# A change to a kernel

A Trainium2 kernel in Tile for eight cores. Each change is traced through the code before it is run; then its result is given, and at the end why.

## The inputs

From the reference program:

~~~python
kernel_name = 'mk_vit_tower_d1_tok_img768_r4_1faef9'
~~~

The reference program's inputs, by name, type and shape, before any split over the cores:

~~~text
x: bfloat16 [64, 12, 224, 224]
L0_tok_channel_weights: bfloat16 [12, 192]
L0_attn_Wq: bfloat16 [192, 192]
L0_attn_bq: bfloat16 [192]
L0_attn_Wk: bfloat16 [192, 192]
L0_attn_bk: bfloat16 [192]
L0_attn_Wv: bfloat16 [192, 192]
L0_attn_bv: bfloat16 [192]
L0_ffn_w_router: bfloat16 [4, 192]
L0_ffn_gamma1: bfloat16 [192]
L0_ffn_beta1: bfloat16 [192]
L0_ffn_w1: bfloat16 [1344, 192]
L0_ffn_b1: bfloat16 [1344]
L0_ffn_w2: bfloat16 [384, 960]
L0_ffn_b2: bfloat16 [384]
~~~

## The kernel

This version passes the check below.

~~~python
import numpy as np
import ml_dtypes
import concourse.bass as bass
from concourse import mybir
from concourse.kernels.custom_comms.mesh import tile_mesh_allgather_device
BF = mybir.dt.bfloat16
F32 = mybir.dt.float32
F32R = mybir.dt.float32r
AF = mybir.ActivationFunctionType
ALU = mybir.AluOpType
AX = mybir.AxisListType
NB = 8
GROUPS = [(0, 2), (2, 8)]
GB = 6
UNITS = [(0, 1), (1, 1), (2, 2), (4, 2), (6, 2)]
SB = 2
T = 98
NT = 196
D = 192
E = 4
M_E = [24, 48, 96, 192]
XF = 6 * 896
def input_shard_spec():
    return {"x": (("core_a", "core_b", "hbm"), None, None, None)}
def _consts():
    parts = {}
    wsel = np.zeros((128, 28))
    for p in range(112):
        wsel[p, (p // 56) * 14 + (p % 56) // 4] = 1
    jm = np.zeros((128, 14))
    for p in range(112):
        jm[p, p // 8] = 1
    segm = np.zeros((128, GB, 128))
    seg8 = np.zeros((128, GB, 8))
    for b in range(GB):
        segm[32, b, 31] = 1
        for e in range(E):
            for s in range(e + 1):
                segm[b * E + e, b, 32 * s:32 * s + 26] = 1
            seg8[b * E + e, b, :M_E[e] // 24] = 1
    segd = np.zeros((128, 2, 4))
    for d in range(D):
        segd[d % 96, d // 96, 0 if d < 24 else 1 if d < 48 else 2 if d < 96 else 3] = 1
    wpos = np.zeros((128, 128))
    wpos[:12, 0:12] = np.eye(12)
    wpos[:12, 32:44] = np.eye(12)
    bpos = np.zeros((128, 128))
    bpos[0, 24] = bpos[0, 56] = 1
    bcast = np.zeros((128, 128))
    for g in range(4):
        bcast[32 * g + 16, 32 * g:32 * g + 32] = 1
    cmask = np.zeros((128, 1))
    cmask[32:57] = 1
    for n, a in (("ident", np.eye(128)), ("wsel", wsel), ("jm", jm), ("segm", segm), ("seg8", seg8),
                 ("segd", segd), ("wpos", wpos), ("bpos", bpos), ("cmask", cmask), ("bcast", bcast), ("e16", np.eye(128)[16] * (np.arange(128) < 1)[:, None])):
        parts[n] = a.reshape(128, -1)
    offs, o = {}, 0
    for n, a in parts.items():
        offs[n] = (o, a.shape[1])
        o += a.shape[1]
    return np.concatenate(list(parts.values()), 1).astype(ml_dtypes.bfloat16), offs
def kernel(tc, ins, outs):
    nc = tc.nc
    V, S, G, PE = nc.vector, nc.scalar, nc.gpsimd, nc.tensor
    mm = PE.matmul
    out = outs[0]
    ins = {k: v[tuple([slice(None)] * len(v.shape))] for k, v in ins.items()}
    out = out[:, :, :]
    x = ins["x"]
    cdata, offs = _consts()
    cdram = nc.inline_tensor(cdata, name="kconsts")
    idram = nc.inline_tensor(np.eye(128, dtype=np.float32), name="kident32")
    with (
        tc.sbuf_pool(name="w", bufs=1) as wp,
        tc.sbuf_pool(name="xp", bufs=4) as xp,
        tc.sbuf_pool(name="sb", bufs=2) as sb,
        tc.sbuf_pool(name="grp", bufs=3) as gp,
        tc.sbuf_pool(name="one", bufs=1) as one,
        tc.psum_pool(name="ps", bufs=4) as ps,
        tc.psum_pool(name="psS", bufs=4) as psS,
    ):
        cst = wp.tile([128, cdata.shape[1]], BF, name="cst")
        nc.sync.dma_start(out=cst[:], in_=cdram[:, :])
        def C(n):
            o, w = offs[n]
            return cst[:, o:o + w]
        e16 = C("e16")[0:1, :]
        ident, wsel, jm, wpos, bpos = C("ident"), C("wsel"), C("jm"), C("wpos"), C("bpos")
        segm = C("segm").rearrange("p (b f) -> p b f", b=GB)
        seg8 = C("seg8").rearrange("p (b f) -> p b f", b=GB)
        segd = C("segd").rearrange("p (c f) -> p c f", c=2)
        id32 = wp.tile([128, 128], F32, name="id32")
        dma = nc.sync.dma_start
        xts = []
        def load_x(b):
            xt = xp.tile([128, XF + 64], BF, name="xt")
            V.memset(xt[0:112, XF:XF + 64], 0.0)
            dma(out=xt[0:112, 0:XF].rearrange("p (g f) -> p g f", g=6),
                in_=x[b].rearrange("(g c) (h r) w -> (c h) g (r w)", g=6, c=2, r=4))
            xts.append(xt)
        wch = wp.tile([12, D], BF, name="wch")
        dma(out=wch[:], in_=ins["L0_tok_channel_weights"][:, :])
        dma(out=id32[:], in_=idram[:, :])
        wq = wp.tile([96, 2, D + 1], BF, name="wq")
        dma(out=wq[:, :, 0:D], in_=ins["L0_attn_Wq"].rearrange("(a p) d -> p a d", p=96))
        wk = wp.tile([96, 2, D], BF, name="wk")
        dma(out=wk[:], in_=ins["L0_attn_Wk"].rearrange("(a p) d -> p a d", p=96))
        dma(out=wq[:, :, D], in_=ins["L0_attn_bq"].rearrange("(a p) -> p a", p=96))
        load_x(0)
        wv = wp.tile([96, 2, D], BF, name="wv")
        dma(out=wv[:], in_=ins["L0_attn_Wv"].rearrange("(a p) d -> p a d", p=96))
        bvr = wp.tile([1, D], BF, name="bvr")
        dma(out=bvr[:], in_=ins["L0_attn_bv"].unsqueeze(0))
        wr = wp.tile([4, D], BF, name="wr")
        dma(out=wr[:], in_=ins["L0_ffn_w_router"][:, :])
        load_x(1)
        alls = [wp.tile([128, 8, SB * 2 * D], BF, name=f"all{i}") for i in range(2)]
        tmpw = alls[0][:].rearrange("p a f -> p (a f)")
        w1 = tmpw[0:96, 0:2688].rearrange("p (a d) -> p a d", a=14)
        w2 = alls[1][:].rearrange("p a f -> p (a f)")[0:96, 0:3840].rearrange("p (a d) -> p a d", a=4)
        b1r = tmpw[96:97, 0:1344]
        dma(out=w1, in_=ins["L0_ffn_w1"].rearrange("(a p) d -> p a d", p=96))
        dma(out=b1r, in_=ins["L0_ffn_b1"].unsqueeze(0))
        gcol = wp.tile([96, 2], BF, name="gcol")
        dma(out=gcol[:], in_=ins["L0_ffn_gamma1"].rearrange("(a p) -> p a", p=96))
        bcol = wp.tile([96, 2], BF, name="bcol")
        dma(out=bcol[:], in_=ins["L0_ffn_beta1"].rearrange("(a p) -> p a", p=96))
        load_x(2)
        w2a = wp.tile([128, 3, D], BF, name="w2a")
        b2r = wp.tile([1, 2 * D], BF, name="b2r")
        dma(out=b2r[:], in_=ins["L0_ffn_b2"].unsqueeze(0))
        load_x(3)
        dma(out=w2, in_=ins["L0_ffn_w2"].rearrange("(a p) d -> p a d", p=96))
        for b in range(4, NB):
            load_x(b)
        idr = wp.tile([128, 128], F32R, name="idr")
        V.tensor_copy(idr[:], id32[:])
        bcr = wp.tile([128, 128], F32R, name="bcr")
        V.tensor_copy(bcr[:], C("bcast"))
        jmr = wp.tile([112, 14], F32R, name="jmr")
        V.tensor_copy(jmr[:], jm[0:112, :])
        G2 = wp.tile([128, 25], F32R, name="G2")
        IG = wp.tile([128, 24], F32R, name="IG")
        WR = wp.tile([128, 4], F32R, name="WR")
        WB = wp.tile([128, D], F32R, name="WB")
        WBT = wp.tile([96, 2, 128], F32, name="WBT")
        G.memset(G2[:].bitcast(F32), 0.0)
        G.memset(IG[:].bitcast(F32), 0.0)
        V.tensor_copy(IG[0:12, 0:12], id32[0:12, 0:12])
        cm = wp.tile([128, 1], F32, name="cm")
        V.tensor_copy(cm[:], C("cmask"))
        def mean_of(src, n, name):
            m = wp.tile([n, 1], F32, name=name)
            V.tensor_reduce(m[:], src, AX.X, ALU.add)
            V.tensor_scalar(m[:], m[:], 1.0 / D, None, ALU.mult)
            return m
        wcm = mean_of(wch[:], 12, "wcm")
        wcf = wp.tile([12, D], F32, name="wcf")
        V.tensor_scalar(wcf[:], wch[:], wcm[:], None, ALU.subtract)
        wcT = wp.tile([97, 2, 128], F32, name="wcT")
        wcS = wp.tile([96, 2, 128], F32, name="wcS")
        G.memset(wcT[:], 0.0)
        G.memset(wcT[96:97, 1, 32:33], 1.0)
        G.memset(wcS[:], 0.0)
        A = wp.tile([97, 2, D], F32, name="A")
        Mq = wp.tile([128, 128], F32R, name="Mq")
        G.memset(Mq[:].bitcast(F32), 0.0)
        def prep_att():
            p = ps.tile([128, 512], F32, name="p")
            for db in range(2):
                PE.transpose(p[0:96, db * 12:db * 12 + 12], wcf[:, 96 * db:96 * db + 96], id32[0:12, 0:12])
            pw_ = p[0:96, 0:24].rearrange("p (a d) -> p a d", a=2)
            V.tensor_copy(wcT[0:96, :, 0:12], pw_)
            V.tensor_copy(wcS[:, :, 12:24], pw_)
            V.tensor_copy(wcS[:, :, 44:56], pw_)
            yield
            p = ps.tile([128, 512], F32, name="p")
            for db in range(2):
                mm(p[0:12, 0:12], lhsT=wcT[0:96, db, 0:12], rhs=wcT[0:96, db, 0:12], start=db == 0, stop=db == 1)
            V.tensor_scalar(IG[0:12, 12:24], p[0:12, 0:12], 1.0 / D, None, ALU.mult)
            p = ps.tile([128, 512], F32, name="p")
            for db in range(2):
                n = 96 + db
                for eb in range(2):
                    mm(p[0:n, db * D:(db + 1) * D], lhsT=wq[:, eb, 96 * db:96 * db + n], rhs=wk[:, eb, :],
                       start=eb == 0, stop=eb == 1)
                S.activation(A[0:n, db, :], p[0:n, db * D:(db + 1) * D], AF.Copy, scale=float(D) ** -0.5)
            yield
            p = ps.tile([128, 512], F32, name="p")
            for d2 in range(2):
                for db in range(2):
                    K = 96 + db
                    mm(p[0:96, 64 * d2:64 * d2 + 33], lhsT=A[0:K, db, 96 * d2:96 * d2 + 96], rhs=wcT[0:K, db, 0:33],
                       start=db == 0, stop=db == 1)
            B1 = wp.tile([96, 2, 33], F32, name="B1")
            V.tensor_copy(B1[:], p[0:96, 0:128].rearrange("p (a d) -> p a d", a=2)[:, :, 0:33])
            yield
            p = ps.tile([128, 512], F32, name="p")
            for d2 in range(2):
                mm(p[0:33, 0:12], lhsT=B1[:, d2, :], rhs=wcT[0:96, d2, 0:12], start=d2 == 0, stop=d2 == 1)
            V.tensor_copy(Mq[0:33, 0:12], p[0:33, 0:12])
            yield
        def prep_tok():
            wvT = wp.tile([96, 2, D], F32, name="wvT")
            p = ps.tile([128, 1024], BF, name="pb", tag="p")
            pv_ = p[0:96, 0:2 * D].rearrange("p (a d) -> p a d", a=2)
            for db in range(2):
                for eb in range(2):
                    PE.transpose(pv_[:, db, 96 * eb:96 * eb + 96], wv[:, eb, 96 * db:96 * db + 96], ident[0:96, 0:96])
            V.tensor_copy(wvT[:], pv_)
            yield
            wrT = wp.tile([96, 2, 4], F32, name="wrT")
            p = ps.tile([128, 1024], BF, name="pb", tag="p")
            for db in range(2):
                PE.transpose(p[0:96, db * 4:db * 4 + 4], wr[:, 96 * db:96 * db + 96], ident[0:4, 0:4])
            V.tensor_copy(wrT[:], p[0:96, 0:8].rearrange("p (a d) -> p a d", a=2))
            yield
            p = ps.tile([128, 512], F32, name="p")
            mm(p[:, 0:D], lhsT=wpos[0:12, :], rhs=wch[:], start=True, stop=False)
            mm(p[:, 0:D], lhsT=bpos[0:1, :], rhs=bvr[:], start=False, stop=False)
            for db in range(2):
                mm(p[:, 0:D], lhsT=wcS[:, db, :], rhs=wvT[:, db, :], start=False, stop=db == 1)
            wbm = mean_of(p[:, 0:D], 128, "wbm")
            V.tensor_tensor(wbm[:], wbm[:], cm[:], ALU.mult)
            WBf = wp.tile([128, D], F32, name="WBf")
            V.tensor_scalar(WBf[:], p[:, 0:D], wbm[:], None, ALU.subtract)
            G.tensor_copy(WB[:], WBf[:])
            yield
            p = ps.tile([128, 512], F32, name="p")
            for db in range(2):
                PE.transpose(p[0:96, db * 128:db * 128 + 128], WBf[:, 96 * db:96 * db + 96], id32[:])
            S.copy(WBT[:], p[0:96, 0:256].rearrange("p (a d) -> p a d", a=2))
            yield
            p = ps.tile([128, 512], F32, name="p")
            for db in range(2):
                mm(p[0:25, 0:25], lhsT=WBT[:, db, 32:57], rhs=WBT[:, db, 32:57], start=db == 0, stop=db == 1)
            V.tensor_scalar(G2[0:25, :], p[0:25, 0:25], 1.0 / D, None, ALU.mult)
            p = ps.tile([128, 512], F32, name="p")
            for db in range(2):
                mm(p[:, 0:4], lhsT=WBT[:, db, :], rhs=wrT[:, db, :], start=db == 0, stop=db == 1)
            V.tensor_scalar(WR[:], p[:, 0:4], cm[:], None, ALU.mult)
            yield
        NF = 768 + 768 + D
        w1T = wp.tile([97, 2, NF], BF, name="w1T")
        w1e = wp.tile([128, NF + 128], BF, name="w1e")
        w2T = wp.tile([128, 6, D], BF, name="w2T")
        LS = wp.tile([97, 2, 4, 32], F32, name="LS")
        LSh = wp.tile([97, 2, 4, 32], BF, name="LSh")
        LSl = wp.tile([97, 2, 4, 32], BF, name="LSl")
        def prep_ffn():
            gf = wp.tile([96, 2], F32, name="gf")
            bf_ = wp.tile([96, 2], F32, name="bf_")
            sgf = wp.tile([96, 2, 4], F32, name="sgf")
            G.tensor_copy(gf[:], gcol[:])
            G.tensor_copy(bf_[:], bcol[:])
            G.memset(LS[:], 0.0)
            G.memset(LS[96:97, 1, 0, 25:26], 1.0)
            G.memset(w1T[:, :, 768:1536], 0.0)
            G.tensor_tensor(sgf[:], segd[0:96], gf[:].unsqueeze(2).broadcast_to([96, 2, 4]), ALU.mult)
            for db in range(2):
                G.tensor_tensor(LS[0:96, db, :, 0:25], WBT[:, db, 32:57].unsqueeze(1).broadcast_to([96, 4, 25]),
                                sgf[:, db].unsqueeze(2).broadcast_to([96, 4, 25]), ALU.mult)
            G.tensor_tensor(LS[0:96, :, :, 25], segd[0:96], bf_[:].unsqueeze(2).broadcast_to([96, 2, 4]), ALU.mult)
            G.tensor_copy(LSh[:], LS[:])
            G.tensor_tensor(LSl[:], LS[:], LSh[:], ALU.subtract)
            def put(dst_rows, db, src):
                V.tensor_copy(w1T[dst_rows, db, 0:768], src[:, 0:768])
                for q in range(2):
                    d = w1T[dst_rows, db, 768 + 384 * q:1152 + 384 * q].rearrange("p (h r) -> p h r", r=32)[:, :, 0:16]
                    f = src[:, 768 + 192 * q:960 + 192 * q].rearrange("p (h r) -> p h r", r=16)
                    if q == 0:
                        S.activation(d, f, AF.Copy, scale=0.25)
                    else:
                        S.copy(d, f)
                V.tensor_copy(w1T[dst_rows, db, 1536:NF], src[:, 1152:1344])
            put(slice(96, 97), 1, b1r)
            yield
            for db in range(2):
                p = psS.tile([128, 1024], BF, name="pw1", tag="sp")
                for k in range(8):
                    PE.transpose(p[0:96, 96 * k:96 * k + 96], w1[:, k, 96 * db:96 * db + 96], ident[0:96, 0:96])
                V.tensor_copy(w1T[0:96, db, 0:768], p[0:96, 0:768])
                yield
                p = psS.tile([128, 1024], BF, name="pw1", tag="sp")
                for k in range(6):
                    PE.transpose(p[0:96, 96 * k:96 * k + 96], w1[:, 8 + k, 96 * db:96 * db + 96], ident[0:96, 0:96])
                for q in range(2):
                    d = w1T[0:96, db, 768 + 384 * q:1152 + 384 * q].rearrange("p (h r) -> p h r", r=32)[:, :, 0:16]
                    f = p[0:96, 192 * q:192 + 192 * q].rearrange("p (h r) -> p h r", r=16)
                    S.activation(d, f, AF.Copy, scale=0.25 if q == 0 else 1.0)
                V.tensor_copy(w1T[0:96, db, 1536:NF], p[0:96, 384:576])
                yield
            for c in range(4):
                p = ps.tile([128, 512], F32, name="p")
                for db in range(2):
                    K = 96 + db
                    for ls in (LSh, LSl):
                        mm(p[:, 0:432], lhsT=ls[0:K, db].rearrange("p s k -> p (s k)"), rhs=w1T[0:K, db, 432 * c:432 * c + 432],
                           start=db == 0 and ls is LSh, stop=db == 1 and ls is LSl)
                (V.tensor_copy if c % 2 else S.copy)(w1e[:, 432 * c:432 * c + 432], p[:, 0:432])
                yield
            V.tensor_tensor(w1e[:, 1152:1536].rearrange("p (h r) -> p h r", r=32)[:, :, 16],
                            w1e[:, 1152:1536].rearrange("p (h r) -> p h r", r=32)[:, :, 16],
                            ident[:, 31:32].broadcast_to([128, 12]), ALU.add)
            for m in range(3):
                p = ps.tile([128, 512], F32, name="p")
                pw = p[:, 0:2 * D].rearrange("p (m d) -> p m d", m=2)
                for k in range(2):
                    c0 = (2 * m + k) * 128
                    for ob in range(2):
                        for h in range(2):
                            mm(pw[:, k, 96 * ob:96 * ob + 96], lhsT=w2[:, 2 * h + ob, c0:c0 + 128],
                               rhs=ident[0:96, 0:96], start=h == 0, stop=h == 1)
                V.tensor_copy(w2T[:, 2 * m:2 * m + 2, :], pw)
                yield
            w2h = alls[1][:].rearrange("p a f -> p (a f)")[0:96, 3840:5376].rearrange("p (a j g r) -> p a j g r", a=4, j=3, g=4)
            G.memset(w2h, 0.0)
            for a in range(4):
                G.tensor_copy(w2h[:, a, :, :, 0:16], w2[:, a, 768:960].rearrange("p (j g r) -> p j g r", j=3, g=4))
            for j in range(3):
                p = ps.tile([128, 512], F32, name="p")
                for ob in range(2):
                    for h in range(2):
                        mm(p[:, 96 * ob:96 * ob + 96], lhsT=w2h[:, 2 * h + ob, j].rearrange("p g r -> p (g r)"),
                           rhs=ident[0:96, 0:96], start=h == 0, stop=h == 1 and j != 0)
                    if j == 0:
                        for h in range(2):
                            mm(p[:, 96 * ob:96 * ob + 96], lhsT=e16, rhs=b2r[:, D * h + 96 * ob:D * h + 96 * ob + 96],
                               start=False, stop=h == 1)
                V.tensor_copy(w2a[:, j, :], p[:, 0:D])
                yield
        def keep(shape, dt, name, n, val=0.0):
            ts = [one.tile(shape, dt, name=f"{name}{i}") for i in range(n)]
            for t in ts:
                V.memset(t[:] if dt != F32R else t[:].bitcast(F32), val)
            return ts
        pTs = keep([128, 2 * NT], F32R, "pT", 2)
        zsAs = keep([T, 4, 128], F32R, "zsA", 2)
        for t in zsAs:
            G.memset(t[:, :, 32:33].bitcast(F32), 1.0)
        nmWs = keep([T, 4, 128], F32R, "nmW", 2)
        X2s = keep([T, 4, 128], F32R, "X2", 2)
        for t in X2s:
            G.memset(t[:, :, 24:25].bitcast(F32), 1.0)
        X3s = keep([T, 4, 4, 32], F32R, "X3", 2)
        for t in X3s:
            G.memset(t[:, :, :, 25:26].bitcast(F32), 1.0)
            G.memset(t[:, :, 0, 31:32].bitcast(F32), 1.0)
        X12Ts = one.tile([128, NB * NT], F32R, name="X12T")
        X3Ts = one.tile([128, NB * NT], BF, name="X3T")
        nmx = keep([T, 2, 3, 128], BF, "nmx", 2)
        vas = keep([T, 2, 12, 32], BF, "va", 3)
        for t in vas:
            G.memset(t[:, :, :, 16:17], 1.0)
        pws = keep([T, 2, 128], F32, "pw", 2)
        selTs = keep([128, NT], BF, "selT", 2)
        for t in selTs:
            G.memset(t[32:33], 1.0)
        gslTs = keep([128, NT], BF, "gslT", 2)
        lgs = one.tile([T, 2, NB, E], F32, name="lg")
        snds = [one.tile([128, SB, 2, D], BF, name=f"snd{i}") for i in range(2)]
        for t in snds:
            G.memset(t[96:128], 0.0)
        eps1 = one.tile([T, 1], F32, name="eps1")
        V.memset(eps1[:], 1e-5)
        eps2 = one.tile([T, 1], F32, name="eps2")
        V.memset(eps2[:], 1e-11)
        def P3(n=2, w=NT, parts=128, name="p"):
            if name in ("zTp_", "up_", "mp_", "x2p_", "x12p_", "x3p_"):
                t = psS.tile([128, 512], F32, name=name, tag="sp")
            else:
                t = ps.tile([128, 512], F32, name=name, tag="p")
            return t[0:parts, 0:n * w].rearrange("p (a w) -> p a w", a=n)
        def P3b(n=2, w=NT, parts=128, name="pb"):
            t = ps.tile([128, 1024], BF, name=name, tag="p")
            return t[0:parts, 0:n * w].rearrange("p (a w) -> p a w", a=n)
        def stage_a(k):
            b0, n = UNITS[k]
            n2 = 2 * n
            W = n * NT
            pT = pTs[k % 2]
            for ii in range(n):
                xt = xts[b0 + ii]
                o1 = ps.tile([128, 512], F32, name="o1_", tag="p")
                for g in range(6):
                    i = 0
                    for r in range(4):
                        for hf in range(2):
                            o = g * 896 + r * 224 + hf
                            mm(o1[:, g * 28:g * 28 + 28],
                               lhsT=xt[0:112, o:o + 256:2],
                               rhs=wsel[0:112, :], start=i == 0, stop=i == 7)
                            i += 1
                o1s = sb.tile([112, 14, 12], F32R, name="o1s")
                S.copy(o1s[:], o1[0:112, 0:168].rearrange("p (c i) -> p i c", c=12))
                yield
                o2 = P3(1, NT, 12, name="o2_")
                for i in range(14):
                    mm(o2[:, 0, 14 * i:14 * i + 14], lhsT=o1s[:, i, :], rhs=jmr[:], start=True, stop=True)
                S.copy(pT[0:12, ii * NT:ii * NT + NT], o2[:, 0, :])
                yield
            while k >= 2 and k - 2 not in done_u:
                yield
            pq = P3(n2, 24, T, name="pq_")
            for u in range(n2):
                mm(pq[:, u, :], lhsT=pT[:, u * T:u * T + T], rhs=IG[:], start=True, stop=True)
            X2 = X2s[k % 2]
            zsA = zsAs[k % 2]
            pd = sb.tile([T, n2, 12], F32, name="pd")
            rs = sb.tile([T, n2], F32, name="rs")
            V.tensor_copy(X2[:, 0:n2, 0:12], pq[:, :, 0:12])
            V.tensor_tensor(pd[:], pq[:, :, 12:24], X2[:, 0:n2, 0:12], ALU.mult)
            V.tensor_reduce(rs[:], pd[:], AX.X, ALU.add)
            S.activation(rs[:], rs[:], AF.Ln, bias=eps1[:])
            S.activation(rs[:], rs[:], AF.Exp, scale=-0.5)
            yield
            V.tensor_tensor(zsA[:, 0:n2, 0:12], X2[:, 0:n2, 0:12], rs[:].unsqueeze(2).broadcast_to([T, n2, 12]), ALU.mult)
            zTp = P3(n2, T, 128, name="zTp_")
            for u in range(n2):
                mm(zTp[:, u, :], lhsT=zsA[:, u, :], rhs=idr[0:T, 0:T], start=True, stop=True)
            zsT = sb.tile([128, 2 * NT], F32R, name="zsT")
            S.copy(zsT[:, 0:W], zTp.rearrange("p u t -> p (u t)"))
            yield
            up = P3(n, NT, 128, name="up_")
            mm(up.rearrange("p a t -> p (a t)"), lhsT=Mq[:], rhs=zsT[:, 0:W], start=True, stop=True)
            U = sb.tile([128, 2 * NT], F32R, name="U")
            S.copy(U[:, 0:W], up.rearrange("p a t -> p (a t)"))
            yield
            nmW = nmWs[k % 2]
            for ii in range(n):
                s1 = psS.tile([128, 512], F32, name="s1_", tag="sp")
                sv = s1[0:T, 0:2 * NT].rearrange("p (u t) -> p u t", u=2)
                for u in range(2):
                    mm(sv[:, u, :], lhsT=U[:, ii * NT + u * T:ii * NT + u * T + T], rhs=zsT[:, ii * NT:ii * NT + NT],
                       start=True, stop=True)
                V.tensor_reduce(nmW[:, 2 * ii:2 * ii + 2, 32], sv, AX.X, ALU.max, negate=True)
            yield
            mp = P3(n2, T, 128, name="mp_")
            for u in range(n2):
                mm(mp[:, u, :], lhsT=nmW[:, u, :], rhs=idr[0:T, 0:T], start=True, stop=True)
            S.copy(U[32:33, 0:W], mp[32:33].rearrange("p u t -> p (u t)"))
            yield
            pt = sb.tile([T, 2, 2 * NT], F32R, name="pt")
            for ii in range(n):
                s1t = psS.tile([128, 512], F32, name="s1t_", tag="sp")
                for u in range(2):
                    mm(s1t[0:T, u * NT:u * NT + NT], lhsT=zsT[:, ii * NT + u * T:ii * NT + u * T + T],
                       rhs=U[:, ii * NT:ii * NT + NT], start=True, stop=True)
                S.activation(pt[:, ii], s1t[0:T, 0:2 * NT], AF.Exp)
            yield
            ob = P3(n2, 34, T, name="ob_")
            for ii in range(n):
                for u in range(2):
                    for kh in range(2):
                        mm(ob[:, 2 * ii + u, :], lhsT=pt[:, ii, kh * NT + u * T:kh * NT + u * T + T],
                           rhs=zsA[:, 2 * ii + kh, 0:34], start=kh == 0, stop=kh == 1)
            rc = sb.tile([T, n2], F32, name="rc")
            V.reciprocal(rc[:], ob[:, :, 32])
            V.tensor_tensor(X2[:, 0:n2, 12:24], ob[:, :, 0:12], rc[:].unsqueeze(2).broadcast_to([T, n2, 12]), ALU.mult)
            yield
            x2p = P3(n2, T, 128, name="x2p_")
            for u in range(n2):
                mm(x2p[:, u, :], lhsT=X2[:, u, :], rhs=idr[0:T, 0:T], start=True, stop=True)
            X2T = sb.tile([128, 2 * NT], F32R, name="X2T")
            S.copy(X2T[:, 0:W], x2p.rearrange("p u t -> p (u t)"))
            yield
            q2 = P3(n2, 26, T, name="q2_")
            for u in range(n2):
                mm(q2[:, u, 0:25], lhsT=X2T[:, u * T:u * T + T], rhs=G2[:], start=True, stop=True)
            qd = sb.tile([T, n2, 25], F32, name="qd")
            w = sb.tile([T, 2, n2], F32, name="vw")
            var = sb.tile([T, n2], F32, name="var")
            V.tensor_tensor(qd[:], q2[:, :, 0:25], X2[:, 0:n2, 0:25], ALU.mult)
            V.tensor_reduce(var[:], qd[:], AX.X, ALU.add)
            S.activation(w[:, 0], var[:], AF.Ln, bias=eps1[:])
            S.activation(w[:, 1], var[:], AF.Ln, scale=1.0 + 1e-6, bias=eps2[:])
            S.activation(w[:], w[:], AF.Exp, scale=-0.5)
            yield
            X3 = X3s[k % 2]
            V.tensor_tensor(X2[:, 0:n2, 32:57], X2[:, 0:n2, 0:25], w[:, 0].unsqueeze(2).broadcast_to([T, n2, 25]), ALU.mult)
            for u in range(n2):
                G.tensor_tensor(X3[:, u, :, 0:25], X2[:, u, 0:25].unsqueeze(1).broadcast_to([T, 4, 25]),
                                w[:, 1, u:u + 1].unsqueeze(2).broadcast_to([T, 4, 25]), ALU.mult)
            x12p = P3(n2, T, 128, name="x12p_")
            for u in range(n2):
                mm(x12p[:, u, :], lhsT=X2[:, u, :], rhs=idr[0:T, 0:T], start=True, stop=True)
            X12T = X12Ts[:, b0 * NT:(b0 + n) * NT]
            S.copy(X12T, x12p.rearrange("p u t -> p (u t)"))
            yield
            lp = P3(n2, E, T, name="lp_")
            for u in range(n2):
                mm(lp[:, u, :], lhsT=X12T[:, u * T:u * T + T], rhs=WR[:], start=True, stop=True)
            V.tensor_copy(lgs[:, :, b0:b0 + n, :].rearrange("p u b e -> p b u e"),
                          lp.rearrange("p (b u) e -> p b u e", b=n))
            done_a.update(range(b0, b0 + n))
            yield
            x3p = P3(n2, T, 128, name="x3p_")
            for u in range(n2):
                mm(x3p[:, u, :], lhsT=X3[:, u].rearrange("p s k -> p (s k)"), rhs=idr[0:T, 0:T], start=True, stop=True)
            S.copy(X3Ts[:, b0 * NT:(b0 + n) * NT], x3p.rearrange("p u t -> p (u t)"))
            G.memset(X2[:, :, 32:57].bitcast(F32), 0.0)
            done_x.update(range(b0, b0 + n))
            done_u.add(k)
            yield
        done_u = set()
        done_x = set()
        done_a, done_b = set(), set()
        def route(g):
            b0, b1 = GROUPS[g]
            nb = b1 - b0
            while not all(b in done_a for b in range(b0, b1)):
                yield
            lg = lgs[:, :, b0:b1, :]
            n = 2 * nb
            mx = sb.tile([T, n], F32, name="rmx")
            mxv = mx[:].rearrange("p (u b) -> p u b", u=2)
            mxb = mxv.unsqueeze(3).broadcast_to([T, 2, nb, E])
            V.tensor_reduce(mxv, lg, AX.X, ALU.max)
            ex = sb.tile([T, 2, nb, E], F32, name="rex")
            V.tensor_tensor(ex[:], lg, mxb, ALU.subtract)
            S.activation(ex[:], ex[:], AF.Exp)
            V.tensor_reduce(mxv, ex[:], AX.X, ALU.add)
            V.reciprocal(mx[:], mx[:])
            pw = pws[g]
            V.tensor_tensor(pw[:, :, 0:nb * E].rearrange("p u (b e) -> p u b e", b=nb), ex[:], mxb, ALU.mult)
            yield
            R = nb * E
            tp = P3(2, T, 128, name="tp_")
            for u in range(2):
                PE.transpose(tp[:, u, :], pw[:, u, :], id32[0:T, 0:T])
            prow = sb.tile([R, NT], F32, name="prow")
            wa = sb.tile([R, NT + 6], F32, name="wa")
            V.memset(wa[:, NT:NT + 6], 2.0)
            V.tensor_copy(prow[:].rearrange("p (u t) -> p u t", u=2), tp[0:R])
            V.tensor_copy(wa[:, 0:NT], prow[:])
            for k in range(13):
                m8 = sb.tile([R, 8], F32, name="m8")
                V.max(out=m8[:], in_=wa[:])
                V.match_replace(out=wa[:], in_to_replace=m8[:], in_values=wa[:], imm_value=-1.0)
                yield
            V.tensor_scalar(selTs[g][0:R, :], wa[:, 0:NT], 0.0, None, ALU.is_lt)
            G.tensor_tensor(gslTs[g][0:R, :], prow[:], selTs[g][0:R, :], ALU.mult)
            done_r.add(g)
            yield
        hms, done_r = {}, set()
        def grp(b):
            g = 0 if b < GROUPS[0][1] else 1
            return g, b - GROUPS[g][0]
        yTs = [one.tile([128, NT], BF, name=f"yT{b}") for b in range(NB)]
        qks, qas, pts = {}, {}, {}
        lns_ = one.tile([128, 3, NT], F32, name="lns")
        raw_ = {0: one.tile([128, 2, NT], F32R, name="raw0"), 2: one.tile([128, 1, NT], F32R, name="raw2")}
        def mixed(b):
            gi, bi = grp(b)
            cp = P3(1, NT, 128, name="cp_")
            mm(cp[:, 0, :], lhsT=segm[:, bi, :], rhs=selTs[gi][:], start=True, stop=True)
            V.tensor_tensor(yTs[b][:], X3Ts[:, b * NT:b * NT + NT], cp[:, 0, :], ALU.mult)
            yield
        def pre(b):
            yT = yTs[b]
            qk = qks[b] = gp.tile([128, 6, NT], BF, name="qk")
            for m in range(3):
                p = P3(2, NT, 128, name="qk_")
                for k in range(2):
                    f = 768 + (2 * m + k) * 128
                    mm(p[:, k, :], lhsT=w1e[:, f:f + 128], rhs=yT[:], start=True, stop=True)
                S.copy(qk[:, 2 * m:2 * m + 2, :], p)
                yield
            vp = P3(2, D, T, name="vp_")
            for u in range(2):
                mm(vp[:, u, :], lhsT=yT[:, u * T:u * T + T], rhs=w1e[:, 1536:1728], start=True, stop=True)
            S.copy(vas[b % 3][:, :, :, 0:16], vp.rearrange("p u (h r) -> p u h r", h=12))
            yield
        def hidden(g):
            b0, b1 = GROUPS[g]
            for b in range(b0, b1):
                if (b - b0) % 4 == 0:
                    ht = xp.tile([128, XF + 64], BF, name="hmt", tag="xt")
                hm = hms[b] = ht[:, ((b - b0) % 4) * 6 * NT:((b - b0) % 4 + 1) * 6 * NT].rearrange("p (m t) -> p m t", m=6)
                for m in range(3):
                    p = P3(2, NT, 128, name="hm_")
                    for k in range(2):
                        mm(p[:, k, :], lhsT=w1e[:, (2 * m + k) * 128:(2 * m + k + 1) * 128], rhs=yTs[b][:],
                           start=True, stop=True)
                    S.activation(hm[:, 2 * m:2 * m + 2, :], p, AF.Gelu)
                    yield
        def score_step(b, i):
            qk, nx = qks[b], nmx[b % 2]
            j, gpair = i // 2, i % 2
            sps = [psS.tile([128, 512], F32, name="sp", tag="sp") for _ in range(2)]
            def m(u):
                for gg in range(2):
                    r = 32 * (2 * gpair + gg)
                    mm(sps[gg][0:T, u * NT:u * NT + NT], lhsT=qk[r:r + 16, j, u * T:u * T + T],
                       rhs=qk[r:r + 16, 3 + j, :], start=True, stop=True)
            def e():
                for gg in range(2):
                    c0 = 64 * gpair + 32 * gg + 16
                    V.tensor_reduce(nx[:, :, j, c0], sps[gg][0:T, 0:2 * NT].rearrange("p (u k) -> p u k", u=2),
                                    AX.X, ALU.max, negate=True)
            return m, e
        def score_end(b):
            qk, nx = qks[b], nmx[b % 2]
            nT = P3b(3, NT, 128, name="nT_")
            for j in range(3):
                for u in range(2):
                    PE.transpose(nT[:, j, u * T:u * T + T], nx[:, u, j, :], ident[0:T, 0:T])
            qa = qas[b] = sb.tile([128, 3, NT], BF, name="qa")
            V.tensor_tensor(qa[:], nT, qk[:, 0:3, :], ALU.add)
        def expo_step(b, i):
            qk, qa = qks[b], qas[b]
            j, gpair = i // 2, i % 2
            if i == 0:
                pts[b] = sb.tile([T, 3, 4, 2 * NT], BF, name="ptall")
            pt = pts[b]
            sps = [psS.tile([128, 512], F32, name="spt", tag="sp") for _ in range(2)]
            def m(kh):
                for gg in range(2):
                    r = 32 * (2 * gpair + gg)
                    mm(sps[gg][0:T, kh * NT:kh * NT + NT], lhsT=qk[r:r + 17, 3 + j, kh * T:kh * T + T],
                       rhs=qa[r:r + 17, j, :], start=True, stop=True)
            def e():
                for gg in range(2):
                    S.activation(pt[:, j, 2 * gpair + gg, :], sps[gg][0:T, 0:2 * NT], AF.Exp)
            return m, e
        def post(b):
            gi, bi = grp(b)
            pt, va, hm = pts[b], vas[b % 3], hms[b]
            yaT = sb.tile([128, 3, NT], BF, name="yaT")
            raws = {}
            lns = lns_
            for j0, n in ((0, 2), (2, 1)):
                pv = P3(n, NT, 128, name="pv_")
                for j in range(j0, j0 + n):
                    for kh in range(2):
                        for g in range(4):
                            mm(pv[32 * g:32 * g + 32, j - j0, :], lhsT=va[:, kh, 4 * j + g, :],
                               rhs=pt[:, j, g, kh * NT:kh * NT + NT], start=kh == 0, stop=kh == 1,
                               tile_position=(0, 32 * g))
                raws[j0] = raw = raw_[j0]
                S.copy(raw[:], pv)
                yield
            for j0, n in ((0, 2), (2, 1)):
                sm = P3(n, NT, 128, name="sm_")
                mm(sm.rearrange("p a t -> p (a t)"), lhsT=bcr[:], rhs=raws[j0][:].rearrange("p a t -> p (a t)"),
                   start=True, stop=True)
                S.activation(lns[:, j0:j0 + n, :], sm, AF.Ln)
                yield
            S.activation(lns[:], lns[:], AF.Exp, scale=-1.0)
            for j0, n in ((0, 2), (2, 1)):
                G.tensor_tensor(yaT[:, j0:j0 + n, :], raws[j0][:], lns[:, j0:j0 + n, :], ALU.mult)
            yield
            gps = P3(2, 8, T, name="gps_")
            for u in range(2):
                mm(gps[:, u, :], lhsT=gslTs[gi][:, u * T:u * T + T], rhs=seg8[:, bi, :], start=True, stop=True)
            gs = sb.tile([T, 16], F32, name="gs")
            S.copy(gs[:], gps.rearrange("p u k -> p (u k)"))
            yield
            op = P3(2, D, T, name="op_")
            for u in range(2):
                for m in range(6):
                    mm(op[:, u, :], lhsT=hm[:, m, u * T:u * T + T], rhs=w2T[:, m, :], start=m == 0, stop=False)
                for j in range(3):
                    mm(op[:, u, :], lhsT=yaT[:, j, u * T:u * T + T], rhs=w2a[:, j, :], start=False, stop=j == 2)
                if u == 0:
                    yield
            t = sb.tile([T, 2, D], F32, name="t")
            V.tensor_tensor(t[:].rearrange("p u (k f) -> p (u k) f", f=24), op.rearrange("p u (k f) -> p (u k) f", f=24),
                            gs[:].unsqueeze(2).broadcast_to([T, 16, 24]), ALU.mult)
            yield
            bp = P3(2, D, T, name="bp_")
            for u in range(2):
                mm(bp[:, u, :], lhsT=X12Ts[:, b * NT + u * T:b * NT + u * T + T], rhs=WB[:], start=True, stop=True)
            V.tensor_tensor(snds[(b // SB) % 2][0:T, b % SB], bp, t[:], ALU.add)
            if b % SB == SB - 1:
                send(b // SB)
            yield
        def send(g):
            gi = g % 2
            tile_mesh_allgather_device(tc, alls[gi][:], snds[gi][:].rearrange("p b u d -> p (b u d)"),
                                       "R p f -> S p R f", replica_groups=[list(range(8))])
            for r in range(8):
                eng = nc.sync
                eng.dma_start(
                    out=out[r * NB + g * SB:r * NB + g * SB + SB].rearrange("b (u p) d -> p (b u) d", u=2),
                    in_=alls[gi][0:T, r, :].rearrange("p (a d) -> p a d", d=D))
        def idle(n):
            for _ in range(n):
                yield
        def slow(g):
            for _ in g:
                yield
                yield
        def seq(*gens):
            for g in gens:
                yield from g
        def step(g):
            try:
                next(g)
                return True
            except StopIteration:
                return False
        def plan():
            back = [seq(prep_att(), prep_tok(), slow(prep_ffn()))]
            back += [seq(idle(STARTS[i]), stage_a(i)) for i in range(len(UNITS))]
            back += [route(0), route(1)]
            S_, T_, H_, swap = None, None, None, False
            s_next, t_next, s_done, mixed_done, t_done, h_done = 0, 0, 0, 0, 0, -1
            pre_next, pre_done, pre_g, post_next, posts, post_started = 0, 0, None, 0, [], 0
            while post_next < NB:
                if not (H_ and H_[0] == 1):
                    back = [g for g in back if step(g)]
                for g in range(2):
                    if g in done_r and mixed_done == GROUPS[g][0] and all(b in done_x for b in range(*GROUPS[g])):
                        for b in range(*GROUPS[g]):
                            for _ in mixed(b):
                                pass
                        mixed_done = GROUPS[g][1]
                        H_ = (g, hidden(g))
                if T_ is None and t_next < s_done and grp(t_next)[0] <= h_done and t_next - post_started < 2:
                    T_ = 0
                if S_ is None and s_next < pre_done and s_next - t_done < 2:
                    S_ = 0
                if S_ == 6:
                    score_end(s_next)
                    S_, s_next = None, s_next + 1
                    s_done = s_next
                both = []
                if T_ is not None:
                    both.append(expo_step(t_next, T_))
                if S_ is not None:
                    if S_ % 2 == 0:
                        swap = T_ is not None and T_ % 2 == 0
                    both.append(score_step(s_next, S_ ^ swap))
                for h in range(2):
                    for m, _ in both:
                        m(h)
                for _, e in both:
                    e()
                if S_ is not None:
                    S_ += 1
                if T_ is not None:
                    T_ += 1
                    if T_ == 6:
                        T_, t_next = None, t_next + 1
                        t_done = t_next
                if H_ and T_ is None and not posts:
                    for _ in range(6 if H_[0] == 0 else 3):
                        if not step(H_[1]):
                            S.preload_act_table_set("natural_log_exp_and_others")
                            h_done, H_ = H_[0], None
                            break
                if pre_g is None and pre_next < mixed_done and pre_next - t_done < 3:
                    pre_g = pre(pre_next)
                if pre_g and not step(pre_g):
                    pre_next += 1
                    pre_done, pre_g = pre_next, None
                if post_started < t_done and len(posts) < 2:
                    posts.append(post(post_started))
                    post_started += 1
                n = len(posts)
                posts = [g for g in posts if step(g)]
                post_next += n - len(posts)
                back = [g for g in back if step(g)]
        STARTS = [1, 3, 8, 14, 20]
        with tc.manual_schedule(engines={mybir.EngineType.PE, mybir.EngineType.Activation,
                                         mybir.EngineType.DVE, mybir.EngineType.Pool}):
            S.preload_act_table_set("natural_log_exp_and_others")
            plan()
~~~

## The check

Each version is built for the chip and then run in the instruction-level simulator with its race detector on. The run must end, and the outputs must be finite and agree with the reference within bounds. A version can fail by a data race, a semaphore race, a deadlock, NaN or inf, wrong values, a read of memory that it has not written, or a refusal by the build. The simulator fills memory that was never written with NaN and refuses most reads of bytes that still belong to an earlier tile. Tile gives a tile its slot at its first write; tiles of one tag take their slots in the order in which the code first writes them, while other ready work may be reordered; a deadlock over slots is found when the kernel is built. The race detector takes semaphore waits and drains, with what follows from them, as order. Queue order serves between TensorE's matmuls and transposes, except in the row-tile case below; on another engine it does not order a compute instruction's write after an earlier compute instruction's read, whatever the distance. It also counts as data races, when nothing orders them, two engines on one PSUM bank and 32-partition quadrant, reads included; two matmuls from different row tiles of one tiling mode into one bank and quadrant; and two Pool instructions in which different Q7 cores both read or both write the same 16 partitions, the cores being counted from each operand's start partition. A wait on an engine's compute instruction covers its earlier compute instructions. Most reads of SBUF or PSUM bytes last written under another tensor's name are refused, padding included.

## Change 1, to the kernel above

~~~diff
--- before.py
+++ after.py
@@ -101,12 +101,12 @@
         wch = wp.tile([12, D], BF, name="wch")
         dma(out=wch[:], in_=ins["L0_tok_channel_weights"][:, :])
         dma(out=id32[:], in_=idram[:, :])
+        load_x(0)
         wq = wp.tile([96, 2, D + 1], BF, name="wq")
         dma(out=wq[:, :, 0:D], in_=ins["L0_attn_Wq"].rearrange("(a p) d -> p a d", p=96))
         wk = wp.tile([96, 2, D], BF, name="wk")
         dma(out=wk[:], in_=ins["L0_attn_Wk"].rearrange("(a p) d -> p a d", p=96))
         dma(out=wq[:, :, D], in_=ins["L0_attn_bq"].rearrange("(a p) -> p a", p=96))
-        load_x(0)
         wv = wp.tile([96, 2, D], BF, name="wv")
         dma(out=wv[:], in_=ins["L0_attn_Wv"].rearrange("(a p) d -> p a d", p=96))
         bvr = wp.tile([1, D], BF, name="bvr")
@@ -331,8 +331,8 @@
                 yield
         def keep(shape, dt, name, n, val=0.0):
             ts = [one.tile(shape, dt, name=f"{name}{i}") for i in range(n)]
-            for t in ts:
-                V.memset(t[:] if dt != F32R else t[:].bitcast(F32), val)
+            for i, t in enumerate(ts):
+                (V, G)[i % 2].memset(t[:] if dt != F32R else t[:].bitcast(F32), val)
             return ts
         pTs = keep([128, 2 * NT], F32R, "pT", 2)
         zsAs = keep([T, 4, 128], F32R, "zsA", 2)
@@ -365,11 +365,14 @@
         V.memset(eps1[:], 1e-5)
         eps2 = one.tile([T, 1], F32, name="eps2")
         V.memset(eps2[:], 1e-11)
+        BUSY = ('op_', 'x2p_', 'zTp_', 'up_', 'mp_', 'x12p_', 'x3p_', 'pq_', 'q2_', 'lp_', 'qk_')
         def P3(n=2, w=NT, parts=128, name="p"):
             if name in ("zTp_", "up_", "mp_", "x2p_", "x12p_", "x3p_"):
                 t = psS.tile([128, 512], F32, name=name, tag="sp")
             else:
                 t = ps.tile([128, 512], F32, name=name, tag="p")
+            if name in BUSY:
+                mm(t[:, 0:512], lhsT=ident, rhs=cst[:, 0:512], start=True, stop=True)
             return t[0:parts, 0:n * w].rearrange("p (a w) -> p a w", a=n)
         def P3b(n=2, w=NT, parts=128, name="pb"):
             t = ps.tile([128, 1024], BF, name=name, tag="p")
@@ -537,7 +540,8 @@
                 m8 = sb.tile([R, 8], F32, name="m8")
                 V.max(out=m8[:], in_=wa[:])
                 V.match_replace(out=wa[:], in_to_replace=m8[:], in_values=wa[:], imm_value=-1.0)
-                yield
+                if k % ROUTE == ROUTE - 1:
+                    yield
             V.tensor_scalar(selTs[g][0:R, :], wa[:, 0:NT], 0.0, None, ALU.is_lt)
             G.tensor_tensor(gslTs[g][0:R, :], prow[:], selTs[g][0:R, :], ALU.mult)
             done_r.add(g)
@@ -684,6 +688,7 @@
                 eng.dma_start(
                     out=out[r * NB + g * SB:r * NB + g * SB + SB].rearrange("b (u p) d -> p (b u) d", u=2),
                     in_=alls[gi][0:T, r, :].rearrange("p (a d) -> p a d", d=D))
+        ROUTE = 3
         def idle(n):
             for _ in range(n):
                 yield
@@ -762,7 +767,7 @@
                 posts = [g for g in posts if step(g)]
                 post_next += n - len(posts)
                 back = [g for g in back if step(g)]
-        STARTS = [1, 3, 8, 14, 20]
+        STARTS = [0, 3, 8, 14, 20]
         with tc.manual_schedule(engines={mybir.EngineType.PE, mybir.EngineType.Activation,
                                          mybir.EngineType.DVE, mybir.EngineType.Pool}):
             S.preload_act_table_set("natural_log_exp_and_others")
~~~

### Trace

1. The diff, hunk by hunk.
- `load_x(0)` moves ahead of the `wq` loads: `xt` slot 0 and the sync DMA queue.
- `keep` alternates memsets between `V` and `G`: `pT`, `zsA`, `nmW`, `X2`, `X3`, `nmx`, `va`, `pw`, `selT`, `gslT`, index 1 each.
- `P3` gains a matmul of `ident` by `cst[:, 0:512]` into the whole bank, for eleven names in tags `p` and `sp`.
- `route` yields only when `k % ROUTE == ROUTE - 1`; `ROUTE = 3` is set later.
- `STARTS[0]` goes from 1 to 0.

2. `load_x(0)`. It allocates only tag `xt`, and the calls still run 0, 1, 2, 3 and then `range(4, NB)`, so the first-write order in the four slots is the same. Each `xt` is still filled by its own memset (columns `XF:XF + 64`) and DMA (`0:XF`). Nothing in between depends on it.

3. `keep`. Does a Pool memset over all partitions clash with a Pool write that starts elsewhere? `selT1` is now zeroed by `G` from partition 0, then `G.memset(t[32:33], 1.0)` starts at 32. Partition 32 belongs to core 2 in the first and, counted from the start, to core 0 in the second. The Trainium skill's GPSIMD page says consecutive Pool instructions are no barrier between cores and asks for a wait where one reads partitions that a different core wrote in the one before. Both are writes of one tile with overlapping bytes; Tile records WAW and emits the semaphores, so a wait covers the pair. `zsA1`, `X2`, `X3` and `va` follow-ups start at partition 0, so the cores match. The F32R tiles are written through `bitcast(F32)`. All operands are SBUF, legal for Pool.

4. The extra matmul. `cst` is 128 partitions wide and much longer than 512 columns (`ident` 128, `wsel` 28, `jm` 14, `segm` 768), all written by one DMA, so both operands are bf16 and finite. The output is 512 fp32, exactly one bank. K is 128; the real matmuls in the named tiles have K of 98 or 128, so both occupy the full row range and queue order serves on TensorE. Does its `start=True` harm a sum? It precedes every real group in that tile, and each of those opens with its own `start`; for `op_` it is `m == 0` per `u`. Results are overwritten, not added to. It is issued in the same step as the tile's former first write, so slot order is the same: two posts hold at most two `op_` across a yield, out of four slots. Readers come after both matmuls. This place closes.

5. `STARTS[0] = 0`. A "round" is one pass over `back`, with `prep` first in the list. Stage_a(0) now takes its step 1 in round 1. It reads `IG` at step 3 (`pq_`), `Mq` at step 5 (`up_`), `G2` at step 11 and `WR` at step 13. `prep_att` writes `IG` in round 2 and `Mq` in round 4; `prep_tok` takes rounds 5 to 9, writing `G2` and `WR` in round 9. Each write is issued ahead of its read: 2 before 3, 4 before 5, 9 before 11 and 13.

6. `ROUTE`. The name is bound before `plan()` runs, so the closure finds it. The 13 trips yield at k = 2, 5, 8, 11; k = 12 falls through to the `selT` and `gslT` writes and `done_r.add(g)`. The values are the same. The question is what else is timed by those yields: `plan` starts `mixed`, `hidden` and `pre` on `done_r`, `done_x` and `mixed_done`. None of those conditions names `w1e`.

7. When is `w1e` written? `slow(prep_ffn())` starts in round 10 and gives one inner step every two rounds: inner step j falls in round 10 + 2(j - 1). Step 1 is setup and `put`; steps 2 to 5 are the two `db` trips; steps 6 to 9 are c = 0..3, each writing `w1e[:, 432 * c:432 * c + 432]`. So columns 0:432 come in round 20, 432:864 in round 22, 864:1296 in round 24, 1296:1728 in round 26; the column-16 add comes with step 10 in round 28.

8. When does group 0 finish routing? Unit 1 has `idle(3)`, so its step 1 is round 4, `lp_` (step 13) is round 16 and `x3p_` (step 14) is round 17. Unit 0 is earlier. `route(0)` stands after the units in `back`, so round 16 does the softmax part. Round 17 does k = 0..2, round 18 k = 3..5, round 19 k = 6..8, round 20 k = 9..11, round 21 k = 12 and `done_r.add(0)`. With a yield per trip the same walk gives k = 12 in round 29 and `done_r` in round 30, past round 28.

9. What follows round 21? While `hidden(1)` is not pending, each `plan` iteration makes two rounds, so 21 is the first pass of iteration 11. Directly after it, `g in done_r and mixed_done == GROUPS[g][0]` holds and `done_x` has 0 and 1. `mixed(0)` and `mixed(1)` run and `H_ = (0, hidden(0))`. In the same iteration `T_` is None and `posts` is empty, so six steps of `hidden` are issued. For b = 0, m = 0 it reads `w1e` columns 0:256, written in round 20. For m = 1, k = 1 the slice is `w1e[:, 384:512]`; columns 432:512 have no writer issued yet, as c = 1 belongs to round 22. m = 2 reads 512:768, all unwritten.

10. Can Tile hold the matmul until the later copy? Dependencies are taken from accesses in code order, and `manual_schedule` names PE, Activation and DVE, the engines of both sides. The later copy is a write after the read, so it waits for the matmul and not the reverse. `w1e` comes from `wp` with `bufs=1` under its own name, and nothing else writes it. The bytes at 432:512 are therefore unwritten when read. In the same iteration `pre(0)` reads `w1e` from column 768, also unwritten.

11. Weighing. The moved load, memsets, extra matmul and earlier unit 0 close. The shorter route brings `hidden(0)` forward to round 21 while `w1e` is complete only in round 28, and this is fixed by program order, so it is met on every schedule. The first symptom expected is a read of `w1e` bytes never written; a report in terms of NaN is the nearest alternative.

Verdict before the run: it reads memory that it has not written, or goes out of bounds (chance of passing: 3 in 100).

### Result

The version read memory that it had not written, or went out of bounds.

~~~text
concourse.bass_interp.WorkerFailure: Worker process crashed during simulation: 1 (exit code 1), 2 (exit code 1), 3 (exit code 1), 4 (exit code 1), 5 (exit code 1), 6 (exit code 1), 7 (exit code 1), 8 (exit code 1)
Worker 1 raised RuntimeError: Attempt to read data for sbuf tensor w1e_198 (id: 44) accessed memory that's partially uninitialized
(The other workers' errors are in this exception's `raised`, and on stderr.)
~~~

## Trying a fix

Step 9 found it: the partly uninitialized `w1e_198` (id: 44) of worker 1 is `w1e`, read by `hidden(0)` after `ROUTE = 3` advanced `done_r`. The repair must hold `mixed`, `hidden` and `pre` until `w1e` is complete; one gate in `plan` covers them and keeps the shorter route.

~~~diff
--- before.py
+++ after.py
@@ -303,4 +303,5 @@
                             w1e[:, 1152:1536].rearrange("p (h r) -> p h r", r=32)[:, :, 16],
                             ident[:, 31:32].broadcast_to([128, 12]), ALU.add)
+            done_w.add(0)
             for m in range(3):
                 p = ps.tile([128, 512], F32, name="p")
@@ -507,4 +508,5 @@
             yield
         done_u = set()
+        done_w = set()
         done_x = set()
         done_a, done_b = set(), set()
@@ -717,5 +719,5 @@
                     back = [g for g in back if step(g)]
                 for g in range(2):
-                    if g in done_r and mixed_done == GROUPS[g][0] and all(b in done_x for b in range(*GROUPS[g])):
+                    if done_w and g in done_r and mixed_done == GROUPS[g][0] and all(b in done_x for b in range(*GROUPS[g])):
                         for b in range(*GROUPS[g]):
                             for _ in mixed(b):
~~~

The flag is set in round 28, so `hidden(0)` starts in iteration 15, after every `w1e` write. The last `w2a` write comes in iteration 19, long before `post(0)`. `route(1)` ends about round 40, so its assignment to `H_` in iteration 21 cannot overwrite the unfinished `hidden(0)`, which ends in iteration 16. Slots of `xt` are released no later than before. The remaining risk is a fault among the Pool memsets or extra matmuls that the first one hid. Chance of passing: 88 in 100.

The patched version was refused by the build.

~~~text
(Matmult: I-651)Source Kernel "test_kernel:timed_kernel"File "kernel.py",line 473 [INTERNAL_ERROR] [NCC_IXCG864] ISA check failed - Please open a support ticket at https:/issues/new. You may also be able to obtain more information using the 'XLA_IR_DEBUG' and 'XLA_HLO_DEBUG' environment variables.
~~~

### A second try, on top of the first

The first fault no longer shows: no read of `w1e` is reported, and the build now refuses a matmul, `I-651`, with `NCC_IXCG864` at line 473. Counted through the version as patched, line 473 is `mm(q2[:, u, 0:25], ...)`. It is the only `F32R` matmul with an odd count of moving columns, 25; the others have 4, 14, 24, 34, 98 and more. The message names no rule, so evenness is the likely one. The unchanged kernel has this matmul too; what differs is the bf16 matmul that `'q2_'` in `BUSY` puts before it, so that addition likely set it off. `pq_`, `zTp_` and `x2p_` have the same pair with even counts and are not named. The repair makes `G2` 26 columns wide, zero in the last, and keeps the extra matmul.

~~~diff
--- before.py
+++ after.py
@@ -140,5 +140,5 @@
         jmr = wp.tile([112, 14], F32R, name="jmr")
         V.tensor_copy(jmr[:], jm[0:112, :])
-        G2 = wp.tile([128, 25], F32R, name="G2")
+        G2 = wp.tile([128, 26], F32R, name="G2")
         IG = wp.tile([128, 24], F32R, name="IG")
         WR = wp.tile([128, 4], F32R, name="WR")
@@ -235,5 +235,5 @@
             for db in range(2):
                 mm(p[0:25, 0:25], lhsT=WBT[:, db, 32:57], rhs=WBT[:, db, 32:57], start=db == 0, stop=db == 1)
-            V.tensor_scalar(G2[0:25, :], p[0:25, 0:25], 1.0 / D, None, ALU.mult)
+            V.tensor_scalar(G2[0:25, 0:25], p[0:25, 0:25], 1.0 / D, None, ALU.mult)
             p = ps.tile([128, 512], F32, name="p")
             for db in range(2):
@@ -471,5 +471,5 @@
             q2 = P3(n2, 26, T, name="q2_")
             for u in range(n2):
-                mm(q2[:, u, 0:25], lhsT=X2T[:, u * T:u * T + T], rhs=G2[:], start=True, stop=True)
+                mm(q2[:, u, :], lhsT=X2T[:, u * T:u * T + T], rhs=G2[:], start=True, stop=True)
             qd = sb.tile([T, n2, 25], F32, name="qd")
             w = sb.tile([T, 2, n2], F32, name="vw")
~~~

Each `q2` slice already has 26 columns, and `G2` is zeroed whole before its 25 by 25 block is written, so the new column is finite and nothing reads it. The tile grows from 100 to 104 bytes per partition, within its padding. The values of `var` stay the same. The risk is that the unnamed rule is not about evenness, since the unchanged kernel passed with 25 columns. Chance of passing: 66 in 100.

The patched version passed the check.

The run confirms the gate and the 26-column `G2` together (the patched version was not run on a chip). The gate cures the first fault; group 0 now starts one iteration before the original's 16, so most of its shorter route is given up. "so evenness is the likely one" and "likely set it off" are guesses: 25 columns passed unchanged. The refused version also differs from the unchanged kernel in more than that extra matmul. The second try's "nothing reads it" is false of the new column of `G2`: the widened matmul reads it, and what nothing reads is the last column of each `q2` slice. The first try's "must hold `mixed`" is too strong: `mixed` reads no `w1e`, and holding it serves to hold `pre` through `mixed_done`. `w2a`, complete in round 38, has no gate.

## Why change 1 failed

The deciding rule comes from the code: nothing in the start condition tests `w1e`. The kernel before the change was protected only by its yield per trip, which put `done_r` in round 30.

The build's refusal has no settled rule. Widening the `q2` matmul to an even count was followed by a pass, but the unchanged kernel passed with the odd one, so an odd count alone does not explain it.

A chip would be harmed by the first fault too (not run): the code puts the weight copy after the matmul, so the matmul would use leftover bytes.

The trace in hindsight. The forecast was right. Steps 7 to 9 decided it, and their rounds recount.

One remark is false as worded. Step 10 says of `w1e` "nothing else writes it", but the `V.tensor_tensor` add also writes column 16 of each 32-column block in 1152:1536. Columns 432:512 are untouched by it, so the finding stands.

The result settles step 11's doubt: the read was refused as partly uninitialized, not reported as NaN. The trace named no second fault, and the later refusal by the build at the `q2` matmul was not foreseen. The patched version keeps the extra matmuls and passes, so they do not by themselves bar a build.

To carry over. When a change alters the yields or the start of a generator in a hand-interleaved schedule, whether it sets a flag or writes what is read behind one, recount the rounds at which the flag is set against the rounds at which every tensor read behind that flag is fully written, since a consumer may have been protected only by the old delay.
